# A change to a kernel

A Trainium2 kernel in Tile. Each change is traced through the code before it is run; then its result is given, and at the end why.

## The inputs

From the reference program:

~~~python
kernel_name = 'mk_adj_resnorm_d4_adj_256_8a2271'
~~~

The reference program's inputs, by name, type and shape:

~~~text
x: float32 [128, 64, 256]
adj: float32 [128, 64, 64]
nodemask: float32 [128, 64]
L0_gnn_W1: float32 [5, 256, 512]
L0_gnn_b1: float32 [5, 512]
L0_gnn_W2: float32 [5, 512, 256]
L0_gnn_b2: float32 [5, 256]
L0_gnn_fusion_w: float32 [5]
L1_gnn_W: float32 [256, 256]
L1_gnn_b: float32 [256]
L2_gnn_W: float32 [256, 256]
L2_gnn_conv_w: float32 [4]
L2_gnn_conv_b: float32 [1]
L3_gnn_weight: float32 [5, 256, 256]
L3_gnn_w_ih: float32 [768, 256]
L3_gnn_w_hh: float32 [768, 256]
L3_gnn_b_ih: float32 [768]
L3_gnn_b_hh: float32 [768]
~~~

## The kernel

This version passes the check below. Parts that the changes do not touch are left out, as marked.

~~~python
from contextlib import ExitStack, nullcontext
import numpy as np
import concourse.bass as bass
import concourse.tile as tile
from concourse import mybir
from concourse._compat import with_exitstack
F32 = mybir.dt.float32
AF = mybir.ActivationFunctionType
ALU = mybir.AluOpType
AX = mybir.AxisListType
PSUM = bass.MemoryType.PSUM
B, N, D, HID, L = 128, 64, 256, 512, 5
NG, NJ = 5, 25
GROUPS = [
# ... lines 15 to 20 left out
CB = 8
H = CB * N // 2
NCH = B // CB
NP = CB // 2
NE = 15
RUNS = [[(0, 25)], [(0, 9)], [(0, 1), (9, 6)], [(6, 3), (12, 3)], [(3, 3), (9, 3)]]
PER = [5, 14, 16, 21, 21]
TR = max(n * len(g) for n, g in zip(PER, GROUPS))
def kind(g, nb):
    return min(g, 3) + (g > 2 and nb < PER[g])
class Unit:
    def __init__(self, g, first):
        self.g, self.n = g, len(GROUPS[g])
        self.tiles = [(b, min(PER[g], B - b)) for b in range(first, min(B, first + 4 * PER[g]), PER[g])]
        self.rows = [nb * self.n for _, nb in self.tiles]
        self.off = [sum(self.rows[:t]) for t in range(len(self.tiles))]
        self.cols = sum(self.rows)
        self.b0, self.nb = first, sum(nb for _, nb in self.tiles)
        self.same, t = [], 0
        while t < len(self.tiles):
            nb = self.tiles[t][1]
            u = t + sum(m == nb for _, m in self.tiles[t:])
            self.same.append((slice(t, u), nb, nb * self.n, kind(g, nb)))
            t = u
UNITS = [Unit(g, b) for g in (1, 2, 3, 4, 0) for b in range(0, B, 4 * PER[g])]
NU = len(UNITS)
XP = 40
# ... lines 48 to 89 stand in the diff
def gnn_stack(
    ctx: ExitStack,
    tc: tile.TileContext,
    x: bass.AP,
    adj: bass.AP,
    maskT: bass.AP,
    w1: bass.AP,
    b1T: bass.AP,
# ... lines 98 to 110 left out
    c_ident: bass.AP,
    c_block0: bass.AP,
    c_eye0: bass.AP,
    out: bass.AP,
):
    nc = tc.nc
    wp = ctx.enter_context(tc.tile_pool(name="wp", bufs=1))
    small = ctx.enter_context(tc.tile_pool(name="small", bufs=4))
    keep = ctx.enter_context(tc.tile_pool(name="keep", bufs=1))
    pg = ctx.enter_context(tc.tile_pool(name="pg", bufs=5, space=PSUM))
    pt = ctx.enter_context(tc.tile_pool(name="pt", bufs=3, space=PSUM))
    dram = ctx.enter_context(tc.tile_pool(name="dram", bufs=1, space=bass.MemoryType.DRAM))
# ... lines 123 to 128 left out
    powers, evictions, relus, tanhs = [], [], [], []
# ... lines 130 to 139 left out
    def inv_sqrt(*a):
        return inv_sqrt_end(*inv_sqrt_begin(*a))
# ... lines 142 to 154 left out
        nb = None
        if "a" in by:
            nb = small.tile([128, NP], F32, name="nb")
            nc.vector.scalar_tensor_tensor(nb[:r, :n], mv[:r, :n, 0], -1.0, rs[:r, :n], op0=ALU.mult, op1=ALU.mult)
        return mv, rs, nb
    def norm_apply(y, mv, rs, nb, by="v", n=NP, r=128):
# ... lines 161 to 179 left out
    mhalf = wp.tile([128, NP], F32, name="mhalf")
    nc.vector.memset(mhalf, -0.5)
    xa = [dram.tile([min(XP, B - b), NJ, D], F32, name=f"xa{b}") for b in range(0, B, XP)]
    xb = dram.tile([B, N - NJ, D], F32, name="xb")
# ... lines 184 to 186 left out
    def psum0(name):
        taken[0] += 1
        if taken[0] % 8 < 5:
            return pg.tile([128, 512], F32, tag="pg", name=name)
        return psum(name)
    def load_adj(c):
        aB = keep.tile([128, NP, N], F32, name="aB", bufs=1)
        ac = adj[c * CB : (c + 1) * CB].rearrange("(p two) n m -> two n p m", two=2)
        for two in range(2):
            b = slice(two * N, (two + 1) * N)
            nc.sync.dma_start(Ab[b, :, b], ac[two])
        for two in range(2):
            for r in range(2):
                o = two * N + 32 * r
                for v in range(2):
                    nc.sync.dma_start(
                        aB[o : o + 32, :, 32 * v : 32 * v + 32], ac[two, 32 * v : 32 * v + 32, :, 32 * r : 32 * r + 32]
                    )
        adjs[c] = aB
    def load_x(c):
        xt = keep.tile([128, NP, D], F32, name="xt", bufs=5)
# ... lines 208 to 213 stand in the diff
        xts[c] = xt
    def halves(x):
        return lambda q, k: x[:, q, k * 128 : (k + 1) * 128]
    def gather(src, m, name, pool=keep, tag="ag", bufs=1):
        a = pool.tile([128, 2, NP * 128], F32, tag=tag, name=name, bufs=bufs)
        for k in range(2):
            p = psum("pa")
            for q in range(NP):
                nc.tensor.matmul(p[:, q * 128 : (q + 1) * 128], src(q, k), m[:, q, :], start=True, stop=True)
            with tc.high_priority():
# ... lines 224 to 229 stand in the diff
    poly0 = keep.tile([128, NP, 128], F32, name="poly0")
    def mid(c, first=False):
        aB = adjs.pop(c)
        A01 = keep.tile([128, NP, 128], F32, name="A01", bufs=4)
        with tc.issue_after(evictions[-1].ins) if first else nullcontext():
            aT = keep.tile([128, NP, N], F32, name="aT", bufs=1)
            nc.vector.transpose(aT, aB)
        with tc.issue_after(evictions[-1].ins) if first else nullcontext():
            nc.vector.tensor_scalar(A01, Ab, 0.0, None, op0=ALU.not_equal)
        if not first:
            yield
        rsum = small.tile([128, NP], F32, name="rsum")
        with tc.issue_after(evictions[-1].ins) if first else nullcontext():
            nc.vector.tensor_reduce(rsum, Ab, AX.X, ALU.add)
        rdeg = small.tile([128, NP], F32, name="rdeg")
        nc.vector.tensor_scalar(rdeg, rsum, 1.0, None, op0=ALU.add)
        root = inv_sqrt_begin(rdeg, NP, 128, "d1")
        rinv = small.tile([128, NP], F32, name="rinv")
        nc.vector.tensor_scalar(rinv, rsum, 1e-9, None, op0=ALU.add)
        nc.vector.reciprocal(rinv, rinv)
        nc.vector.tensor_scalar(rsum, rsum, 1e-9, None, op0=ALU.add)
        if not first:
            yield
        dg = keep.tile([128, NP, N], F32, name="dg", bufs=1)
# ... lines 254 to 257 left out
        nc.scalar.activation(poly, dg, AF.Identity, scale=cw[:, 2:3])
# ... lines 259 to 267 left out
        for two in range(2):
# ... lines 269 to 296 left out
        xt = xts.pop(c)
# ... lines 298 to 324 left out
        for u in range(NP // 2):
# ... lines 326 to 333 left out
            if not first:
                yield
            nc.vector.tensor_add(xt[:, 2 * u : 2 * u + 2, :], v, xt[:, 2 * u : 2 * u + 2, :])
        if not first:
            yield
        norm = norm_stats(xt)
        norm = norm_root(*norm)
        yield
        norm_apply(xt, *norm)
        state[c] = (xt, A01)
        yield
    def both(*gens):
        for g in gens:
            yield from g
    def const_later(src, shape, name):
        return const(src, shape, name, nc.gpsimd)
    ctx.enter_context(tc.manual_schedule(engines={mybir.EngineType.PE}))
    with ExitStack() as c0:
        w0 = c0.enter_context(tc.tile_pool(name="w0", bufs=1))
        work = c0.enter_context(tc.tile_pool(name="work0", bufs=1))
        W1, W2 = {}, {}
        F = w0.tile([128, 2, B, NE], F32, name="F")
        later = {}
# ... lines 357 to 375 stand in the diff
            if after == "later":
                later[i] = nodes
            else:
                with tc.issue_after(after.ins) if after else nullcontext():
                    nodes()
            loads[i] = a, xg
# ... lines 382 to 465 stand in the diff
            a = work.tile([TR, 4, NJ], F32, name="a", bufs=3)
            for ts, nb, _, _ in u.same:
# ... lines 468 to 474 stand in the diff
                    row += nb * m
            turned[i] = a
        def spread_out(i):
            u = UNITS[i]
            xg = loads.pop(i)[1]
            a = turned.pop(i)
            AT = work.tile([TR, 4, TR], F32, name="AT", bufs=4)
            for ts, nb, r, k in u.same:
                o, c, w = 0, 0, ts.stop - ts.start
                for _, m in RUNS[u.g]:
                    with tc.high_priority():
                        last = nc.vector.tensor_mul(
                            AT[:r, ts, o : o + nb * m].rearrange("p t (b n) -> p t b n", n=m),
                            a[:r, ts, None, c : c + m].to_broadcast([r, w, nb, m]),
                            block0[:r, None, k, o : o + nb * m].rearrange("p t (b n) -> p t b n", n=m)
                            .to_broadcast([r, w, nb, m]),
                        )
                    o, c = o + nb * m, c + m
                evictions.append(last)
            A[i] = AT, xg
        def aggregate(i):
            u = UNITS[i]
            AT, xg = A[i]
            ag0 = work.tile([128, 2, 512], F32, name="ag0", bufs=2)
            for ks in ((0, 1),) if not i else ((0,), (1,)):
                ps = [psum0("pa0") for _ in ks]
# ... lines 501 to 526 left out
        def factors0(g):
            w = work.tile([128, 4, 2, 128], F32, name="w7", bufs=2)
            v = W1[g].rearrange("p k (u j e) -> p k j u e", u=2, j=2)
            nc.gpsimd.tensor_add(w[:, 1], v[:, 0, 1], v[:, 1, 1])
            nc.gpsimd.tensor_sub(w[:, 3], v[:, 0, 0], v[:, 0, 1])
            nc.gpsimd.tensor_sub(w[:, 2], w[:, 1], v[:, 0, 0])
            nc.gpsimd.tensor_sub(w[:, 0], v[:, 1, 0], w[:, 2])
            F7[g] = lambda i, p: {
                1: v[:, 0, 0, p], 2: v[:, 1, 0, p], 4: v[:, 1, 1, p],
                3: w[:, 0, p], 5: w[:, 1, p], 6: w[:, 2, p], 7: w[:, 3, p],
            }[i]
# ... lines 538 to 541 left out
            t = work.tile([128, 4, 256], F32, name="t7", bufs=1)
# ... lines 543 to 579 left out
        def supports(i):
# ... lines 581 to 583 left out
            for v in range(0, len(u.tiles), 2):
                p = psum0("ps").rearrange("p (t d) -> p t d", t=2)
                ts = range(v, min(v + 2, len(u.tiles)))
# ... lines 587 to 602 left out
        def add(i):
            u = UNITS[i]
            AT, xg = A.pop(i)
# ... lines 606 to 619 left out
            return lambda: add_up(i, u, z, xg)
        def add_up(i, u, z, xg):
            if u.g < 2:
                zv = z[:, :, : u.cols].rearrange("p k (b n) -> p k b n", n=u.n)[:, :, :, : min(NE, u.n)]
                Fv = F[:, :, u.b0 : u.b0 + u.nb, : min(NE, u.n)]
                o = zv if u.g == 0 else Fv
                nc.vector.tensor_add(o, Fv, zv)
                Z[i] = z, xg
                return
            for ts, nb, r, _ in u.same:
                w, o = ts.stop - ts.start, 0
                b0 = u.tiles[ts.start][0]
                for f, m in RUNS[u.g]:
                    for k in range(2):
                        Fv = F[:, k, b0 : b0 + w * nb, f : f + m].rearrange("p (t b) n -> p t b n", t=w)
                        zv = z[:, k, u.off[ts.start] : u.off[ts.start] + w * r].rearrange("p (t c) -> p t c", t=w)
                        zv = zv[:, :, o : o + nb * m].rearrange("p t (b n) -> p t b n", n=m)
                        nc.vector.tensor_add(Fv, Fv, zv)
                    o += nb * m
        def turn_sum(i):
            yield
            z, xg = Z[i]
            zt = work.tile([128, 2, 16, 32], F32, name="zt", bufs=1)
# ... lines 643 to 652 stand in the diff
        def finish_turned(i):
            zr, xg = Z.pop(i)
            for v in range(0, 4, 2):
                nc.vector.tensor_add(xg[:u0, v : v + 2], zr[:u0, v : v + 2], xg[:u0, v : v + 2])
                yield
            def store():
                for t, (b, nb) in enumerate(UNITS[i].tiles):
                    nc.sync.dma_start(xa[b // XP][b % XP : b % XP + nb], xg[: u0, t, :])
            yield from pieces_of_norm(xg, 4, u0, store)
        def finish(i):
            u = UNITS[i]
            z, xg = Z.pop(i)
            for v in range(0, len(u.tiles), 2):
                p = psum0("pse").rearrange("p (t d) -> p t d", t=2)
                ts = range(v, min(v + 2, len(u.tiles)))
                for t in ts:
                    r = u.rows[t]
                    for k in range(2):
                        nc.tensor.transpose(
                            p[:r, t - v, k * 128 : (k + 1) * 128], z[:, k, u.off[t] : u.off[t] + r], ident
                        )
                yield
                r = u.rows[v]
                if u.rows[ts[-1]] == r:
                    nc.vector.tensor_add(xg[:r, v : v + len(ts), :], p[:r, : len(ts), :], xg[:r, v : v + len(ts), :])
                else:
                    for t in ts:
                        r = u.rows[t]
                        nc.vector.tensor_add(xg[:r, t, :], p[:r, t - v, :], xg[:r, t, :])
                yield
            for ts, _, r, _ in u.same:
# ... lines 684 to 690 stand in the diff
            t = keep.tile([128, NP, D], F32, tag="xt", name="xo", bufs=5)
            nc.sync.dma_start(t[:, :m], x[:, NJ + NP * i : NJ + NP * i + m, :])
            XO[i] = t[:, :m]
        def pieces_of_norm(y, n, r, store):
            st = small.tile([128, NP, 6], F32, name="st")
            mv = small.tile([128, NP, 2], F32, name="mv")
            for p in range(n):
                nc.vector.bn_stats(st[:r, p, :], y[:r, p, :])
                nc.vector.bn_aggr(mv[:r, p, :], st[:r, p, :])
                if p % 2 and p + 1 < n:
                    yield
            ve = small.tile([128, NP], F32, name="ve")
            nc.vector.tensor_scalar(ve[:r, :n], mv[:r, :n, 1], EPS_LN, None, op0=ALU.add)
            mv, rs, _ = norm_root(mv, ve, "v", n, r)
            yield
            for p in range(n):
                norm_apply(y[:, p : p + 1], mv[:, p : p + 1], rs[:, p : p + 1], None, "v", 1, r)
                if p % 2 and p + 1 < n:
                    yield
            store()
            yield
# ... lines 712 to 717 left out
        zero = keep.tile([128, 4, 512], F32, tag="NI", name="zero", bufs=1)[:, 0, :]
        nc.vector.memset(zero, 0.0)
        eye0 = w0.tile([TR, 5, NJ], F32, name="eye0")
        block0 = w0.tile([TR, 5, TR], F32, name="block0")
        nc.scalar.dma_start(eye0, c_eye0)
        load0(0)
        p = psum0("pw")
        for _ in range(WARM):
            nc.tensor.matmul(p, zero[:, :128], zero, start=True, stop=True)
        nc.scalar.dma_start(block0[:, 1:2], c_block0[:, 1:2])
        ident = const(c_ident, [128, 128], "ident", nc.scalar)
        load0(1, "later")
        warm = small.tile([128, 1], F32, name="warm")
        nc.scalar.activation(warm, mhalf[:, :1], AF.Relu)
        b1 = const(b1T, [128, NG * 4], "b1", nc.scalar, w0)
        b2c = const(b2.rearrange("g (k p) -> p (g k)", p=128), [128, NG * 2], "b2", nc.scalar, w0)
# ... lines 734 to 751 stand in the diff
                        p[:, j, :], wls[l][:, k, j * 128 : (j + 1) * 128], ih[:, q, k, :], start=k == 0, stop=k == 1
                    )
# ... lines 754 to 760 stand in the diff
            if todo and next(todo[0][1], todo) is todo:
                todo.pop(0)
        turns = [1, 2, 3, 4, 0]
        starts = [next(i for i, u in enumerate(UNITS) if u.g == g) for g in turns]
        g0 = next(i for i, u in enumerate(UNITS) if u.g == 0)
        written = ExitStack()
        free = {mybir.EngineType.Activation, mybir.EngineType.DVE, mybir.EngineType.Pool}
        for i in range(-2, NU + 1):
# ... lines 769 to 790 stand in the diff
            if g0 < i - 2 < NU - 2:
                fill.append(finish_turned(i - 2))
            if i - 1 in (g0, NU - 2, NU - 1):
                fill.append(finish(i - 1))
            elif g0 < i - 1 < NU - 2:
                fill.append(turn_sum(i - 1))
            todo += [(i, g) for g in fill]
            sums = lambda: None
            if i < 2:
# ... lines 800 to 808 stand in the diff
                    add(i - 1)()
                if i:
                    stage(aggregate, i + 1)
                stage(support, i)
                if not i:
                    aggregate(1)
            elif i < NU:
                sup = supports(i)
                for o in ORDER0[i - 2].split():
                    if o == "L":
                        stage(load_turned, i + 3, 3)
                        stage(load0, i + 3)
                    elif o == "X":
                        stage(spread_out, i + 2)
                    elif o == "P":
                        sums = add(i - 1)
                    elif o == "F":
                        sums()
                    elif o == "A":
                        stage(aggregate, i + 1)
                        if i + 1 < NU and "7" in ORDER0[i - 2]:
                            product, evict = hidden7(i + 1)
                    elif o == "H":
                        stage(hidden, i + 1)
                    elif o == "S":
                        next(sup, None)
                    elif o == "q":
                        advance()
                    elif o == "e":
                        next(early, None)
                    elif i + 1 < NU:
# ... lines 840 to 843 left out
                for _ in sup:
                    pass
            else:
                add(i - 1)()
                folds = [products(0, q) for q in range(3)]
            if i == NU:
                for _ in early:
                    pass
            if i in (g0 + 1, NU):
                while todo:
                    advance()
# ... lines 855 to 864 stand in the diff
                with tc.issue_after(powers[0].ins):
                    later[1]()
# ... lines 867 to 896 stand in the diff
                    nc.vector.tensor_reduce(fm, fw, AX.X, ALU.max, negate=True)
                    fe = small.tile([128, NG], F32, name="fe")
                    with tc.issue_after(relus[3].ins):
                        nc.scalar.activation(fe, fw, AF.Exp, bias=fm)
                    fs = small.tile([128, 1], F32, name="fs")
                    nc.vector.reduce_sum(fs, fe, axis=AX.X)
                    fr = small.tile([128, 1], F32, name="fr")
                    nc.vector.reciprocal(fr, fs)
                    gw = w0.tile([128, NG], F32, name="gw")
                    nc.vector.tensor_scalar(gw, fe, fr, None, op0=ALU.mult)
                    gb2 = w0.tile([128, NG, 2], F32, name="gb2")
                    nc.vector.tensor_mul(gb2, b2c.rearrange("p (g k) -> p g k", k=2), gw[:, :, None].to_broadcast([128, NG, 2]))
            elif i == 1:
                with tc.issue_after(powers[-1].ins):
                    for t in (Ab, AT1, poly0):
                        nc.gpsimd.memset(t, 0.0)
                    eyec = wp.tile([128, N], F32, name="eyec")
                    for two in range(2):
                        b = slice(two * N, (two + 1) * N)
                        nc.gpsimd.dma_start(eyec[b], c_ident[b, b])
                    cw = spread(conv_w, 4, "cw", eng=nc.gpsimd)
                    cb = spread(conv_b, 1, "cb", eng=nc.gpsimd)
                    l1bs = spread(l1b, D, "l1bs", eng=nc.gpsimd)
                    L1W = const_later(l1w.rearrange("(k p) e -> p k e", p=128), [128, 2, D], "L1W")
                    L2W = const_later(l2wT.rearrange("(k p) e -> p k e", p=128), [128, 2, D], "L2W")
# ... lines 922 to 925 left out
            elif i == 4:
                with tc.issue_after(evictions[5].ins):
                    nc.vector.tensor_add(brz, bih[:, 0:4], bhh[:, 0:4])
                ih = keep.tile([128, 4, 2, D], F32, tag="RZ", name="ih", bufs=2)
                wl = keep.tile([128, 4, 2, D], F32, tag="RZ", name="wl", bufs=2)
                wls = [wl[:, l] for l in range(4)] + [ih[:, 3]]
                moves = []
                for q in range(3):
                    moves.append((ih[:, q], wihT[:, q * D : (q + 1) * D].rearrange("(k p) e -> p k e", p=128)))
                for l in range(L):
                    if l:
                        wv = wlT[l].rearrange("(k p) (j a i) -> p k j a i", p=128, j=2, a=NP)
                        for k in range(2):
                            for j in range(2):
                                moves.append((wls[l][:, k].rearrange("p (a j i) -> p j a i", a=NP, j=2)[:, j], wv[:, k, j]))
# ... lines 941 to 949 stand in the diff
        for _ in early:
            pass
        written.close()
    work = ctx.enter_context(tc.tile_pool(name="work", bufs=1, reuse_waits="tile"))
    WHH = work.tile([128, 3, 7, 128], F32, name="WHH")
    V = [work.tile([128, 3, 7, 128], F32, name=f"V{l}") for l in range(L)]
    raw21 = []
    def factors(w):
        nc.vector.tensor_sub(w[:, :, 5, :], w[:, :, 4, :], w[:, :, 0, :])
        nc.vector.tensor_sub(w[:, :, 2, :], w[:, :, 1, :], w[:, :, 5, :])
    def fold():
        w21 = work.tile([128, 3, 128], F32, name="wh21")
        wv = whhT.rearrange("(k p) (q e) -> k p q e", p=128, q=3)
        nc.gpsimd.dma_start(w21, wv[0, :, :, 128:])
        raw21.append(w21[:, 2, :])
        for k in range(2):
            nc.gpsimd.dma_start(WHH[:, :, k, :], wv[k, :, :, :128])
        nc.gpsimd.dma_start(WHH[:, :, 3, :], wv[1, :, :, 128:])
        for l in range(L):
            for q in range(3):
                p = products(l, q) if l else folds[q]
                w = V[l][:, q]
                nc.scalar.copy(w[:, 0:2, :], p[:, :, 0:128])
                nc.scalar.copy(w[:, 3, :], p[:, 1, 128:256])
                if l == L - 1 and q == 2:
                    v21 = work.tile([128, 128], F32, name="v21")
                    nc.scalar.copy(v21, p[:, 0, 128:256])
# ... lines 977 to 988 stand in the diff
        nc.gpsimd.tensor_sub(t[:, 0:2, :], a[:, :, H:], a[:, 0, :].rearrange("p (s n) -> p s n", s=2))
        nc.gpsimd.tensor_sub(t[:, 2, :], a[:, 1, H:], t[:, 0, :])
        nc.gpsimd.tensor_sub(t[:, 3, :], a[:, 1, :H], t[:, 2, :])
        return t
    class Gates:
        def __init__(self, C, sides, name):
            self.C, self.sides, self.name = C, sides, name
# ... lines 996 to 1007 left out
        def bank(self, s):
            return pg.tile([128, 2, H], F32, tag="pg", name=f"p{s}{self.name}")
# ... lines 1010 to 1021 left out
        def sum(self, i):
            v = self.C[:, :, 1, H:] if i == 7 else self.C[:, :, 0, :H] if i == 2 else self.C[:, :, 0, H:]
            nc.vector.tensor_add(v, self.b if i == 2 else self.d, self.copies.pop({7: 7, 2: 1, 3: 6}[i]))
    class Chunk:
# ... lines 1026 to 1028 left out
        def transpose(self, src, k, name):
            p = psum(name)
            for q in range(NP):
                nc.tensor.transpose(p[:, q * 128 : (q + 1) * 128], src(q, k), ident)
            return p
# ... lines 1034 to 1067 left out
        def begin(self, name):
            if name == "rz":
                self.RZ = keep.tile([128, 2, 2, NP * 128], F32, tag="RZ", name="RZ", bufs=2)
# ... lines 1071 to 1152 left out
                p = pg.tile([128, 2, H], F32, tag="pg", name="pl")
# ... lines 1154 to 1189 left out
                nb = small.tile([128, NP], F32, name="nb")[:, :2]
# ... lines 1191 to 1204 left out
        def output(self):
# ... lines 1206 to 1216 left out
            mv, rs, _ = norm
            nb = small.tile([128, NP], F32, name="nb")
# ... lines 1219 to 1222 left out
        def close(self, norm=None):
            if self.c < NCH - 2:
                norm_apply(self.xt, *self.norm, "a")
            elif norm:
                mv, rs, _ = norm
                nb = small.tile([128, NP], F32, name="nb")
# ... lines 1229 to 1235 left out
    rows = []
    weights = fold()
    for c in (0, 1):
        for _ in range(4):
# ... lines 1240 to 1246 left out
    for _ in weights:
# ... lines 1248 to 1250 left out
    before = None
# ... lines 1252 to 1260 left out
    def step(s):
# ... lines 1262 to 1300 left out
        before = x
# ... lines 1302 to 1316 left out
    x.last = True
    x.keep_n = keep.tile([128, NP, D], F32, tag="xt", name="wz", bufs=5).rearrange("p q d -> p (q d)")
# ... lines 1319 to 1349 left out
def _constants():
    ident = np.eye(128, dtype=np.float32)
    block = np.zeros((TR, 5, TR), np.float32)
    eye = np.zeros((TR, 5, NJ), np.float32)
    for g, nb in [(0, PER[0]), (1, PER[1]), (2, PER[2]), (3, PER[3]), (3, B % PER[3])]:
        graph = np.concatenate([np.repeat(np.arange(nb), n) for _, n in RUNS[g]])
        local = np.concatenate(
            [sum(m for _, m in RUNS[g][:i]) + np.tile(np.arange(n), nb) for i, (_, n) in enumerate(RUNS[g])]
# ... lines 1358 to 1399 left out
~~~

## The check

Each version is built for the chip and then run in the instruction-level simulator with its race detector on. The run must end, and the outputs must be finite and agree with the reference within bounds. A version can fail by a data race, a semaphore race, a deadlock, NaN or inf, wrong values, a read of memory that it has not written, or a refusal by the build. The simulator fills memory that was never written with NaN and refuses most reads of bytes that still belong to an earlier tile. Tile gives a tile its slot at its first write; tiles of one tag take their slots in the order in which the code first writes them, while other ready work may be reordered; a deadlock over slots is found when the kernel is built.

## Change 1, to the kernel above

~~~diff
--- before.py
+++ after.py
@@ -48,42 +48,42 @@
 EPS_LN = 1e-5
 WARM = 4
 ORDER0 = """
-X P L A F S q 1 2 q S 6 b q 5 S q 7 q S g q 4 3 d c q q q q q
-X P L A F S q 1 2 q S 6 b q 5 S q 7 q S g q 4 3 d c q q q q q
-X P L A F S q 1 2 q S 6 b q 5 S q 7 q S g q 4 3 d c q q q q q
-X P L A F S q 1 2 q S 6 b q 5 S q 7 q S g q 4 3 d c q q q q q
-X P L A F S q 1 2 q S 6 b q 5 S q 7 q S g q 4 3 d c q q q q q
-X P L A F S q 1 2 q S 6 b q 5 S q 7 q S g q 4 3 d c q q q q q
-X P L A F S q 1 2 q S 6 b q 5 S q 7 q S g q 4 3 d c q q q q q
-X P L A F S q 1 2 q S 6 b q 5 S q 7 q S g q 4 3 d c q q q q q
-X P L A F S q 1 2 e q S 6 b q 5 S q 7 q S g e q 4 e 3 d c q q q e q e q
-X P L A F e S q 1 2 e q S 6 b q 5 e S q 7 q S g e q 4 e 3 d c q e q q e q q
-X P L A F e S q 1 2 e q S 6 b q 5 e S q 7 q S g e q 4 e 3 d c q e q q e q q
-X P L A F e S q 1 2 e q S 6 b q 5 e S q 7 q S g e q 4 e 3 d c q e q q e q q
-X P L A F e S q 1 2 e q S 6 b q 5 e S q 7 q S g e q 4 e 3 d c q e q q e q q
-X P L A F e S q 1 2 e q S 6 b q 5 e S q 7 q S g e q 4 e 3 d c q e q q e q q
+X q A P 1 q S L 2 6 5 b 7 S q g S F 3 4 c S d q
+X A S 1 2 q q 5 6 S L q q P 7 q S g q 4 F 3 q c S b q d
+X A P q q 1 q S q 6 S 2 q 5 L 7 S S b g q q q 4 d 3 F c q
+X A S q q 1 P 6 2 L 5 S q F 7 q S 4 d q g q 3 c b S q q
+A L 1 X q 2 q S 6 5 q 7 P F 4 q q q q q q q q S g d q S q b 3 q q S c
+A X q q P S q L q 1 q q 2 F q S 6 q q q 5 b q q S q q q 7 q S 4 g d 3 c q q
+X A 1 q S 2 q 6 5 q 7 P S L S q q 4 d g q q S F q q b q q q 3 q c
+X A S S 1 2 6 q 5 b 7 S P L g q q F S q 4 q 3 d c q
+X A P 1 2 F L e 6 q q 5 q S 7 q q S g b q q 4 e q q S q e d 3 S c e
+X A L P 1 F 2 e S S 6 e b e e e 5 7 S g q q 3 q S q e c q 4 d q e
+X A e P q 1 2 F S S 6 e e L 5 q q S 7 q b q e 4 g S q q 3 d q q c q e q q
+X A e e P 1 2 L F 6 S q q q q e q 5 S 7 q S g b q 3 q 4 q d c q S q e q
+X e A 1 S L 2 e P b e e F e 6 q q q S q 5 7 e 4 q g S q 3 q q c d e q q e q e q q e S e
+X A L e P 1 6 e q q e q q 2 S F q e b 5 7 q q 4 q S q S q e q g e 3 q q e q S d e c
 """.strip().split("\n")
 ORDERS = {
     "p": """
-u3 u4 R1 r1 t7 p R2 u7 l R5 h f0 f1 e R6 r6 d0 N1 A2 n1 N2 B2 p S2 N6 R7 X2 r7
-n6 T2 p N5 R4 y A7 U2 N7 S7 n7 p S4 R3 B7 A3 N4 S3 X7 d1 N3 B3 X3 X4 G p T4 T3
+t7 h u4 R1 u3 p l R2 u7 R5 r1 f0 f1 R6 d0 N1 r6 N2 n1 A2 e S2 B2 p R7 X2 N6 r7
+n6 T2 p A7 N5 R4 N7 S7 U2 n7 S4 p R3 N4 B7 A3 N3 S3 X7 d1 X4 B3 G p X3 T4 T3 y
 """,
     "8": """
-u4 l R1 R5 R2 t7 u3 f0 u7 e r1 R6 f1 N1 h p n1 p N2 d1 A2 r6 B2 N6 S2 d0 R7 N5
-r7 X2 p n6 A7 R4 N7 p y n7 R3 B7 S4 S7 N4 A3 T2 X7 X4 N3 S3 B3 X3 U2 p T4 G T3
+u4 t7 u3 R1 R5 p l f0 p u7 f1 h R2 d0 r1 R6 N1 n1 d1 N2 N6 p A2 r6 n6 S2 B2 y
+e R7 X2 N5 r7 A7 R4 N7 p n7 B7 S4 R3 N4 p S7 A3 X4 N3 B3 X7 S3 G X3 T2 p T3 U2
+T4
 """,
     "9": """
-u4 t7 l R1 R5 p R2 r1 u7 A2 u3 f0 h d0 R6 f1 p r6 p N1 d1 n1 N2 S2 B2 X2 R7 N6
-r7 N5 n6 T2 N7 A7 U2 y R4 n7 R3 p S4 S7 e B7 N4 A3 S3 G N3 p X7 X4 B3 X3 p T4
-T3
+t7 h R1 u4 R5 u3 r1 R2 A2 p u7 f0 R6 r6 d0 f1 N1 n1 N2 S2 l R7 r7 N6 n6 N5 B2 X2
+N7 A7 p d1 T2 R4 R3 p U2 S7 n7 e S4 y A3 B7 N4 S3 G N3 p X7 B3 X3 X4 T3 T4 p
 """,
     "0": """
-l u4 t7 u3 R1 u7 R5 f0 R2 r1 R6 f1 N1 A2 h n1 r6 N2 S2 N6 R7 n6 B2 y N5 r7 p X2
-N7 d0 T2 A7 n7 p B7 p e d1 U2 S7 R4 R3 A3 G S4 N4 p S3 N3 B3 X4 X3 T4 X7 T3
+t7 u4 h u3 u7 R1 R5 R2 r1 R6 f0 r6 f1 e N1 n1 A2 S2 N2 R7 N6 r7 n6 l B2 p N5 X2
+A7 N7 T2 d0 n7 R4 d1 p R3 B7 p S7 G S4 p A3 U2 N3 N4 B3 S3 X4 y X3 T3 X7 T4
 """,
     "1": """
-u4 p t7 u3 f0 R1 R2 u7 R5 h l r1 f1 R6 r6 N1 N2 e n1 A2 N6 d0 R7 S2 B2 n6 r7 N5
-p A7 N7 X2 n7 d1 T2 y p R4 B7 p R3 S7 A3 U2 S4 N3 B3 N4 S3 G X7 X3 X4 T4 T3 p
+p t7 R1 u7 u4 f0 u3 d0 R2 r1 R5 e A2 f1 R6 N1 n1 N2 r6 N6 n6 B2 p R7 S2 N5 r7 h
+l N7 n7 X2 y A7 T2 R4 R3 d1 p B7 p A3 U2 S7 N4 N3 S4 S3 B3 X4 G X3 T4 X7 T3 p
 """,
 }
 @with_exitstack
@@ -208,6 +208,8 @@
         b = c * CB
         for two in range(2):
             for o, m, v in ((0, NJ, xa[b // XP][b % XP : b % XP + CB]), (NJ, N - NJ, xb[b : b + CB])):
+                if o == 0 and c in direct:
+                    continue
                 nc.sync.dma_start(
                     xt[two * N + o : two * N + o + m], v.rearrange("(p two) n d -> two n p d", two=2)[two]
                 )
@@ -224,6 +226,7 @@
                 nc.scalar.copy(a[:, k, :], p)
         return a
     adjs, xts = {}, {}
+    direct = (0, 1)
     state = {}
     Ab = keep.tile([128, NP, 128], F32, name="Ab")
     AT1 = keep.tile([128, NP, 128], F32, name="AT1")
@@ -357,19 +360,18 @@
         loads, A, AG, HG, S2, Z, XO = {}, {}, {}, {}, {}, {}, {}
         def load0(i, after=None):
             u = UNITS[i]
-            qa = {0: [nc.sync, nc.scalar, nc.gpsimd, nc.sync], 1: [nc.sync, nc.scalar]}.get(i, [nc.sync])
+            qa = [nc.sync, nc.scalar, nc.gpsimd, nc.sync]
             qx = nc.gpsimd if i < 3 else nc.sync
-            a = work.tile([TR, 4, NJ], F32, name="a", bufs=3) if u.g == 1 else None
+            a = None if i else work.tile([TR, 4, NJ], F32, name="a", bufs=3)
             xg = work.tile([TR, 4, D], F32, name="xg", bufs=5)
-            w = u.n if u.g < 2 else NE
             runs = []
             for t, (b0, nb) in enumerate(u.tiles):
                 row = 0
                 for f, m in RUNS[u.g]:
                     runs.append((slice(row, row + nb * m), t, slice(b0, b0 + nb), slice(f, f + m)))
                     row += nb * m
-            for rows, t, b, f in runs if u.g == 1 else ():
-                qa[t % len(qa)].dma_start(a[rows, t, :w], adj[b, f, 0:w])
+            for rows, t, b, f in () if i else runs:
+                qa[t % len(qa)].dma_start(a[rows, t, : u.n], adj[b, f, 0 : u.n])
             def nodes():
                 for rows, t, b, f in runs:
                     qx.dma_start(xg[rows, t, :], x[b, f, :])
@@ -382,84 +384,63 @@
         def prep(i):
             u = UNITS[i]
             a, xg = loads.pop(i)
-            ae = work.tile([TR, 4, NJ], F32, name="ae", bufs=2)
+            ae = work.tile([TR, 4, NJ], F32, name="ae", bufs=1)
             A0 = work.tile([TR, 4, TR], F32, name="A0", bufs=1)
             AT = work.tile([TR, 4, TR], F32, name="AT", bufs=4)
             p = psum0("pT").rearrange("p (t n) -> p t n", t=4)
-            scale, last = [], evictions[-1] if evictions else None
-            for ts, nb, r, k in u.same:
-                w, c = ts.stop - ts.start, 0
-                step = w if i else 2
-                parts = [slice(t, min(t + step, ts.stop)) for t in range(ts.start, ts.stop, step)]
-                for f, m in [(0, u.n)] if u.g < 2 else RUNS[u.g]:
-                    with tc.issue_after(last.ins) if last else nullcontext():
-                        nc.vector.tensor_add(
-                            ae[:r, ts, c : c + m], a[:r, ts, f : f + m], eye0[:r, k, None, c : c + m].to_broadcast([r, w, m])
-                        )
-                    c += m
-                av = ae[:r, ts, : u.n]
-                deg = small.tile([TR, w], F32, name="deg")
-                nc.vector.tensor_reduce(deg[:r], av, AX.X, ALU.add)
-                dinv = inv_sqrt(deg[:r], w, r, "d0")
-                nc.vector.tensor_mul(av, av, dinv[:, :, None].to_broadcast([r, w, u.n]))
-                for ps in parts:
-                    o, c, n = 0, 0, ps.stop - ps.start
-                    for _, m in RUNS[u.g]:
-                        nc.vector.tensor_mul(
-                            A0[:r, ps, o : o + nb * m].rearrange("p t (b n) -> p t b n", n=m),
-                            ae[:r, ps, None, c : c + m].to_broadcast([r, n, nb, m]),
-                            block0[:r, None, k, o : o + nb * m].rearrange("p t (b n) -> p t b n", n=m)
-                            .to_broadcast([r, n, nb, m]),
-                        )
-                        o, c = o + nb * m, c + m
-                    for t in range(ps.start, ps.stop):
-                        nc.tensor.transpose(p[:r, t, :r], A0[:r, t, :r], ident[:r, :r])
-                    d = dinv[:, ps.start - ts.start : ps.stop - ts.start, None]
-                    scale.append((AT[:r, ps, :r], p[:r, ps, :r], d.to_broadcast([r, n, r])))
+            scale, (ts, nb, r, k) = [], u.same[0]
+            w, n = ts.stop - ts.start, u.n
+            nc.vector.tensor_add(ae[:r, ts, :n], a[:r, ts, :n], eye0[:r, k, None, :n].to_broadcast([r, w, n]))
+            av = ae[:r, ts, :n]
+            deg = small.tile([TR, w], F32, name="deg")
+            nc.vector.tensor_reduce(deg[:r], av, AX.X, ALU.add)
+            dinv = inv_sqrt(deg[:r], w, r, "d0")
+            nc.vector.tensor_mul(av, av, dinv[:, :, None].to_broadcast([r, w, n]))
+            for v in range(0, w, 2):
+                ps = slice(v, v + 2)
+                nc.vector.tensor_mul(
+                    A0[:r, ps, :r].rearrange("p t (b n) -> p t b n", n=n),
+                    ae[:r, ps, None, :n].to_broadcast([r, 2, nb, n]),
+                    block0[:r, None, k, :r].rearrange("p t (b n) -> p t b n", n=n).to_broadcast([r, 2, nb, n]),
+                )
+                for t in range(v, v + 2):
+                    nc.tensor.transpose(p[:r, t, :r], A0[:r, t, :r], ident[:r, :r])
+                scale.append((AT[:r, ps, :r], p[:r, ps, :r], dinv[:, ps, None].to_broadcast([r, 2, r])))
             for v in scale:
                 with tc.high_priority():
                     evictions.append(nc.vector.tensor_mul(*v))
             A[i] = AT, xg
-        def norm_all():
-            nc.vector.tensor_add(AL, AL, eye1[:, None, :].to_broadcast([128, 32, 32]))
-            roots = w0.tile([128, 3, 128], F32, name="roots")
-            deg, s, r = (roots[:, v] for v in range(3))
-            all_deg, deg = deg, deg.rearrange("p (g b) -> p g b", g=4)
-            seg = AU[:, 16:20, :].rearrange("p b n -> p (b n)").rearrange("p (b s) -> p b s", s=4)
-            nc.vector.tensor_reduce(seg, AL[:, :, 3:15].rearrange("p b (s m) -> p b s m", m=3), AX.X, ALU.add)
-            nc.vector.tensor_add(deg[:, 2, :], seg[:, :, 1], seg[:, :, 3])
-            nc.vector.tensor_add(deg[:, 3, :], seg[:, :, 0], seg[:, :, 2])
-            nc.vector.tensor_add(deg[:, 1, :], seg[:, :, 2], seg[:, :, 3])
-            nc.vector.tensor_add(deg[:, 1, :], deg[:, 1, :], AL[:, :, 0])
-            nc.vector.tensor_reduce(deg[:, 0, :], AL[:, :, 0:NJ], AX.X, ALU.add)
-            nc.vector.scalar_tensor_tensor(s, all_deg, 0.0, all_deg, op0=ALU.is_equal, op1=ALU.add)
-            return all_deg, s, r
-        def norm_root_of(g, all_deg, s, r):
-            v = slice(32 * max(g - 1, 0), 32 * max(g - 1, 0) + 32)
-            powers.append(nc.gpsimd.tensor_tensor(r[:, v], s[:, v], mhalf[:, :1].to_broadcast([128, 32]), ALU.pow))
-            nc.vector.scalar_tensor_tensor(s[:, v], all_deg[:, v], 0.0, r[:, v], op0=ALU.not_equal, op1=ALU.mult)
-            return s
-        def norm_group(g, dinv):
-            n, o = len(GROUPS[g]), 0
-            d = dinv.rearrange("p (g b) -> p g b", g=4)[:, max(g - 1, 0), :, None]
-            S = AS[len(nts) % 2]
-            nts[g] = []
+        def load_graphs(lo, hi):
+            nc.sync.dma_start(AL[:, lo:hi, :], adj[:, lo:hi, :])
+        def identity(lo, hi):
+            d = graphs[:, : NJ * (N + 1)].rearrange("p (i k) -> p i k", k=N + 1)[:, lo:hi, 0]
+            nc.vector.tensor_scalar(d, d, 1.0, None, op0=ALU.add)
+        def norm_group(g):
+            n, o = len(GROUPS[g]), sum(len(GROUPS[v]) ** 2 for v in range(g))
+            S, T = (r2[:, v, o : o + n * n].rearrange("p (i j) -> p i j", j=n) for v in range(2))
+            C = AL[:, :n, :n]
+            if g > 1:
+                C, at = S, []
+                for f, m in RUNS[g]:
+                    at.append((sum(k for _, k, _ in at), m, f))
+                for i, k, f in at:
+                    for j, m, e in at:
+                        nc.vector.tensor_copy(S[:, i : i + k, j : j + m], AL[:, f : f + k, e : e + m])
+            deg, s, r = (roots[:, v, g, :n] for v in range(3))
+            nc.vector.tensor_reduce(deg, C, AX.X, ALU.add)
+            nc.vector.scalar_tensor_tensor(s, deg, 0.0, deg, op0=ALU.is_equal, op1=ALU.add)
+            powers.append(nc.gpsimd.tensor_tensor(r, s, mhalf[:, :1].to_broadcast([128, n]), ALU.pow))
             yield
-            for f, m in RUNS[g]:
-                nc.vector.tensor_mul(S[:, :, f : f + m], AL[:, :, f : f + m], d.to_broadcast([128, 32, m]))
-            yield
-            nc.vector.transpose(AU.rearrange("p b n -> p (b n)"), S.rearrange("p b n -> p (b n)"))
-            yield
-            for f, m in RUNS[g]:
-                nc.vector.tensor_mul(S[:, :, o : o + m], AU[:, :, f : f + m], d.to_broadcast([128, 32, m]))
-                o += m
+            nc.vector.scalar_tensor_tensor(s, deg, 0.0, r, op0=ALU.not_equal, op1=ALU.mult)
+            nc.vector.tensor_mul(S, C, s[:, :, None].to_broadcast([128, n, n]))
+            turned_last = nc.vector.tensor_mul(T, S.rearrange("p i j -> p j i"), s[:, :, None].to_broadcast([128, n, n]))
+            nts[g], o = [], 0
             for f, m in RUNS[g]:
                 nt = dram.tile([B, m, n], F32, name=f"nt{g}{f}")
-                for v in range(4):
-                    nc.sync.dma_start(
-                        nt[32 * v : 32 * v + 32].rearrange("b j i -> j b i"), S[32 * v + f : 32 * v + f + m, :, :n]
-                    )
+                nc.sync.dma_start(nt, T[:, o : o + m, :])
                 nts[g].append(nt)
+                o += m
+            evictions.append(turned_last)
             yield
         def load_turned(i):
             u = UNITS[i]
@@ -468,7 +449,7 @@
                 row, b0 = 0, u.tiles[ts.start][0]
                 w = ts.stop - ts.start
                 for nt, (_, m) in zip(nts[u.g], RUNS[u.g]):
-                    nc.sync.dma_start(
+                    reads[i] = nc.sync.dma_start(
                         a[row : row + nb * m, ts, : u.n],
                         nt.rearrange("b m n -> (b m) n")[b0 * m : (b0 + w * nb) * m].rearrange("(t r) n -> r t n", t=w),
                     )
@@ -643,10 +624,12 @@
             nc.vector.transpose(zt.rearrange("p k b f -> p (k b f)"), z.rearrange("p k c -> p (k c)"))
             zd = dram.tile([512, D], F32, name="zd", bufs=2)
             zv = zd.rearrange("(b n) (k w f) -> w n k b f", n=32, k=2, w=4)
-            for v in range(4):
-                nc.sync.dma_start(zv[v], zt[32 * v : 32 * v + 32])
-            zr = work.tile([TR, 4, D], F32, name="zr", bufs=1)
-            nc.sync.dma_start(zr[: u0], zd[: 4 * u0].rearrange("(t r) d -> r t d", r=u0))
+            zr = work.tile([128, 4, D], F32, name="zr", bufs=1)
+            with tc.high_priority():
+                for v in range(4):
+                    nc.sync.dma_start(zv[v], zt[32 * v : 32 * v + 32])
+                for t in range(4):
+                    nc.sync.dma_start(zr[:, t, :], zd[t * u0 : t * u0 + 128])
             Z[i] = zr, xg
             yield
         u0 = PER[0] * NJ
@@ -684,7 +667,18 @@
                 def store():
                     for t in range(ts.start, ts.stop):
                         b, nb = u.tiles[t]
-                        nc.sync.dma_start(xa[b // XP][b % XP : b % XP + nb], xg[: u.rows[t], t, :])
+                        k = min(nb, max(0, len(direct) * CB - b))
+                        for v in range(k):
+                            c, w = divmod(b + v, CB)
+                            q, two = divmod(w, 2)
+                            with tc.high_priority():
+                                nc.sync.dma_start(
+                                    xts[c][two * N : two * N + NJ, q, :], xg[v * NJ : (v + 1) * NJ, t, :]
+                                )
+                        if k < nb:
+                            nc.sync.dma_start(
+                                xa[b // XP][b % XP + k : b % XP + nb], xg[k * NJ : u.rows[t], t, :]
+                            )
                 yield from pieces_of_norm(xg[:, ts], ts.stop - ts.start, r, store)
         def load_others(i):
             m = min(NP, N - NJ - NP * i)
@@ -734,18 +728,20 @@
         fw = spread(fusion_w, NG, "fw", w0, nc.scalar)
         def load_first(g):
             W1[g] = w0.tile([128, 2, HID], F32, name="W1", bufs=2)
-            nc.sync.dma_start(W1[g], w1[g].rearrange("(k p) e -> p k e", p=128))
+            with tc.high_priority() if g > 1 else nullcontext():
+                nc.sync.dma_start(W1[g], w1[g].rearrange("(k p) e -> p k e", p=128))
         def load_second(g):
             W2[g] = w0.tile([128, 4, D], F32, name="W2", bufs=2)
             nc.sync.dma_start(W2[g], w2[g].rearrange("(k p) e -> p k e", p=128))
         load_first(1)
-        nts, turned = {}, {}
-        r1 = keep.tile([128, 2, 1024], F32, tag="RZ", name="AL", bufs=2).rearrange("p s (b n) -> p s b n", b=32)
-        r2 = keep.tile([128, 2, 1024], F32, tag="RZ", name="AU", bufs=2).rearrange("p s (b n) -> p s b n", b=32)
-        AL, AU, AS = r1[:, 0], r1[:, 1], [r2[:, 0], r2[:, 1]]
-        eye1 = w0.tile([128, 32], F32, name="eye1")
+        nts, turned, reads = {}, {}, {}
+        graphs = keep.tile([128, 2048], F32, tag="RZ", name="AL", bufs=2)
+        AL = graphs[:, : NJ * N].rearrange("p (i j) -> p i j", j=N)
+        r2 = keep.tile([128, 2, 1024], F32, tag="RZ", name="AU", bufs=2)
+        roots = w0.tile([128, 3, NG, NJ], F32, name="roots")
+        load_graphs(0, 9)
         def products(l, q):
-            p = psum0("pf").rearrange("p (j e) -> p j e", j=2)
+            p = pg.tile([128, 512], F32, tag="pg", name="pf").rearrange("p (j e) -> p j e", j=2)
             for j in range(2):
                 for k in range(2):
                     nc.tensor.matmul(
@@ -754,7 +750,9 @@
             return p
         early = both(mid(0), mid(1))
         def stage(f, i, first=0):
-            if first <= i < NU:
+            if f is load0 and first:
+                load0(i, first)
+            elif first <= i < NU:
                 f(i)
         todo = []
         def advance():
@@ -769,22 +767,28 @@
             if i == 2:
                 written.enter_context(tc.manual_schedule(engines=free))
             if i == 1:
-                factors0(2)
+                with tc.issue_after(powers[-1].ins):
+                    factors0(2)
             if i == 0:
+                rest = [norm_group(g) for g in (2, 3, 4, 0)]
                 with tc.issue_after(evictions[-1].ins):
-                    roots = norm_all()
+                    identity(9, NJ)
+                    for g in rest:
+                        next(g)
+            for k in (2, 3, 4):
+                if i == starts[k - 1] - 1:
+                    load_first(turns[k])
+                if i == starts[k - 1]:
+                    load_second(turns[k])
             while todo and todo[0][0] < i - 1:
                 advance()
             fill = []
-            if 0 <= i < 4:
-                g = (2, 3, 4, 0)[i]
-                fill.append(norm_group(g, norm_root_of(g, *roots)))
             k = next((k for k in (2, 3, 4) if i == starts[k] - 2), 0)
             if k:
                 factors0(turns[k])
             for f, j in ((others, i), (load_others, i + 2)):
                 for o in range(10):
-                    if min(o + 1, 9) == j:
+                    if min(o + 1, 9) == j and i > -1:
                         v = f(o)
                         if f is others:
                             fill.append(v)
@@ -800,9 +804,10 @@
                 with tc.issue_after(evictions[-1].ins) if evictions else nullcontext():
                     while todo:
                         advance()
-                stage(load_turned, i + 3, 3)
+                if i:
+                    stage(load_turned, i + 3, 3)
                 if i >= 0:
-                    stage(load0, i + 3)
+                    stage(load0, i + 3, reads[2])
                 if i > 0:
                     stage(spread_out, i + 2)
                 if i > 0:
@@ -855,10 +860,22 @@
             if i == -1:
                 hidden(0)
                 with tc.issue_after(evictions[1].ins):
-                    prep(1)
+                    identity(0, 9)
+                    for _ in norm_group(1):
+                        pass
+                    load_turned(1)
+                    load_turned(2)
+                    spread_out(1)
             else:
-                if i <= 0:
-                    prep(i + 2)
+                if i < 0:
+                    prep(0)
+                if i == 0:
+                    with tc.issue_after(evictions[-1].ins):
+                        spread_out(2)
+                        for g in rest:
+                            for _ in g:
+                                pass
+                    load_turned(3)
                 if i < 2:
                     stage(hidden, i + 1)
             if i == -2:
@@ -867,30 +884,19 @@
                 nc.scalar.dma_start(block0[:, 2:3], c_block0[:, 2:3])
                 load_second(1)
                 load0(2, powers[0])
-                with tc.issue_after(powers[0].ins):
-                    nc.gpsimd.memset(r2, 0.0)
-                    for v in range(4):
-                        b = slice(32 * v, 32 * v + 32)
-                        nc.gpsimd.dma_start(eye1[b], c_ident[b, b])
-                for v in range(4):
-                    b = slice(32 * v, 32 * v + 32)
-                    nc.sync.dma_start(AL[b], adj[b, 0:32, 0:32].rearrange("b i j -> i b j"))
-                load_first(2)
             elif i == -1:
                 with tc.issue_after(powers[-1].ins):
                     nc.gpsimd.memset(F, 0.0)
-                load_second(2)
-                for ks in (slice(3, 5), slice(0, 1)):
-                    nc.sync.dma_start(block0[:, ks], c_block0[:, ks])
-            for k in (2, 3, 4):
-                if i == starts[k - 1] - 1:
-                    load_first(turns[k])
-                if i == starts[k - 1]:
-                    load_second(turns[k])
+                with tc.issue_after(reads[2].ins):
+                    load_graphs(9, NJ)
+                    load_first(2)
+                    load_second(2)
+                    load_others(0)
+                    for ks in (slice(3, 5), slice(0, 1)):
+                        nc.sync.dma_start(block0[:, ks], c_block0[:, ks])
             if i > 4:
-                with tc.issue_after(powers[-1].ins):
-                    for m in moves[3 * (i - 5) : 3 * (i - 4)]:
-                        nc.gpsimd.dma_start(*m)
+                for m in moves[3 * (i - 5) : 3 * (i - 4)]:
+                    nc.gpsimd.dma_start(*m)
             if i == 0:
                 with tc.issue_after(evictions[2].ins):
                     fm = small.tile([128, 1], F32, name="fm")
@@ -941,9 +947,10 @@
                     else:
                         moves.append((wls[l], wlT[l].rearrange("(k p) e -> p k e", p=128)))
             elif i == g0 - 1:
-                load_adj(0)
-            elif i == g0 + 1:
-                for c in (0, 1):
+                with tc.issue_after(reads[g0 - 2].ins):
+                    load_adj(0)
+            elif i == g0:
+                for c in direct:
                     load_x(c)
             elif i == g0 + 3:
                 load_adj(1)
@@ -977,12 +984,13 @@
                     raw21.append(v21)
                 nc.vector.tensor_add(w[:, 4, :], p[:, 0, 128:256], w[:, 3, :])
                 nc.vector.tensor_sub(w[:, 6, :], w[:, 0, :], p[:, 0, 128:256])
-                if q == 2:
+                if q == 2 and l:
                     factors(V[l])
-                if q == 2 and l == 0:
-                    nc.vector.tensor_add(WHH[:, :, 4, :], w21, WHH[:, :, 3, :])
-                    nc.vector.tensor_sub(WHH[:, :, 6, :], WHH[:, :, 0, :], w21)
-                    factors(WHH)
+                if l == 1 and q < 2:
+                    if q:
+                        nc.vector.tensor_add(WHH[:, :, 4, :], w21, WHH[:, :, 3, :])
+                        nc.vector.tensor_sub(WHH[:, :, 6, :], WHH[:, :, 0, :], w21)
+                    factors(WHH if q else V[0])
                 yield
     def sums(a, name):
         t = work.tile([128, 4, H], F32, tag="T" + name, name="T" + name, bufs=2)
~~~

### Trace

1. The diff, hunk by hunk.
- ORDER0 and ORDERS get new strings. Lines 15-20 and the later consumers of ORDERS are not shown.
- `load_x` skips the `xa` part for `c in direct`; `direct = (0, 1)` is new.
- `load0` loads `a` only for unit 0; `prep` is reduced to one uniform group.
- `norm_all`, `norm_root_of` and the old `norm_group` go. `load_graphs`, `identity` and a batch-on-partition `norm_group` replace them (`graphs`, `r2`, `roots`).
- `load_turned` records `reads[i]`. `turn_sum` loads `zr` as 128 partitions in four DMAs.
- `finish.store` writes the first 16 graphs straight into `xts`.
- `load_first`, `products` (tag `pg`), `stage` and the driver loop are altered; `load_x` moves from `g0 + 1` to `g0`; the `fold` factor order changes.

2. Units. PER = [5, 14, 16, 21, 21] and spans 4*PER give g1: 0, 56, 112; g2: 0, 64; g3: 0, 84; g4: 0, 84; g0: 0, 20, ..., 120. So NU = 16, `starts` = [0, 3, 5, 7, 9] and `g0` = 9. ORDER0 needs NU - 2 = 14 lines and has 14.

3. New `prep`. Only `prep(0)` is called, at i = -2. Unit 0 has four tiles of 14 graphs, hence one entry in `u.same`, w = 4. Two evictions follow, so `evictions[1]` at i = -1 exists. This closes by count.

4. Graph normalisation. `graphs` has 2048 columns; `AL` takes 25*64 = 1600. `identity` views 25*65 = 1625 columns, and its last diagonal element is 24*65 = 1560, inside `AL`. Rows 0-9 come from `load_graphs(0, 9)`, and group 1 reads `AL[:, :9, :9]`. Rows 9-25 are loaded at i = -1, and `identity(9, NJ)` plus the other groups follow at i = 0. Offsets in `r2` are 0, 625, 706, 755 and 791, ending at 827, below 1024. For g > 1, `C = S` is filled by copies over all run pairs before the reduction. Every element read has an earlier writer in the code.

5. Names used early. `reads[2]` is set by `load_turned(2)` at i = -1, before `issue_after(reads[2].ins)` in the same trip. `rest` is set at i = 0 before its use. `reads[g0 - 2]` = `reads[7]` is set by `L` at i = 4 and used at i = 8. `load_turned(3)` is called at i = 0 after group 2's `nts` exists.

6. `zr`. u0 = 125, and the last load is `zd[375 : 503]` of 512 rows. The four `zv[v]` stores fill all of `zd`. Rows 500-502 land on partitions 125-127 of `zr`, and `finish_turned` reads only `zr[:u0]`. Harmless.

7. Direct stores. Unit 9 has tiles at b = 0, 5, 10, 15 with five graphs each. k = 5, 5, 5, 1. For b = 15, one graph goes to `xts[1]` and four go to `xa[0][16:20]` from rows 25 to 125. The map q, two = divmod(w, 2) matches "(p two) n d -> two n p d". `finish(9)` enters `todo` at i = 10, so `xts` must exist by then, which explains why `load_x` moved to i = 9.

8. What else does `load_x` read? For every chunk it still reads `xb[b : b + CB]` with all N - NJ = 39 nodes. Those nodes come from `others(o)`, o = 0..9, each covering up to four nodes of all 128 graphs: `load_others` takes `x[:, NJ + NP * i : ...]`, so piece 9 is nodes 36-38 of `xb`. The body of `others` is left out, but its generator goes into `fill`, and nothing else shown supplies `xb`.

9. When are these pieces emitted? `if min(o + 1, 9) == j` with j = i puts `others(8)` and `others(9)` both in `fill` at i = 9. They are only queued in `todo`; each `q` advances the head by one `next`. Before the change `load_x` sat at i = 10, after `if i in (g0 + 1, NU): while todo: advance()`. At i = 9 no such drain runs, since g0 + 1 = 10.

10. Count the advances at i = 9. The line is ORDER0[7]: "X A S S 1 2 6 q 5 b 7 S P L g q q F S q 4 q 3 d c q". It holds six `q`. If `others` runs through `pieces_of_norm`, as its visible signature and the drain suggest, n = 4 gives a yield after p = 1, a yield after the root, a yield inside the apply loop, then `store()` and a yield. The store is emitted by the fourth `next`, and the fifth pops the generator. So `others(8)` uses five of the six, and `others(9)` (n = 3, same yields) gets one. Its store needs nine advances in all.

11. Could leftovers or another drain change that? The opening `while todo and todo[0][0] < i - 1` drains only tags below 8. Leftovers from i = 8 would only use up advances; there ORDER0[6] has 13 `q`, enough for `others(7)`. The other letters' shown branches do not advance `todo`; the four hidden lines handle the remaining product letters. So `load_x(0)` and `load_x(1)` are written before the store of `others(9)`.

12. Consequence. Tile takes dependencies in code order: the `load_x` read of `xb[0:16, 36:39]` precedes its only write, so the later store waits for the read (a write after read) rather than the reverse. That is ordered, hence no race, and not a cycle. The bytes of `xb` have never been written, so they hold NaN. The `load_x` reads for chunks 0 and 1 meet NaN in nodes 36-38 of `xb`, and `mid` would feed `xt` into its computation (lines partly left out), ending in `norm_stats(xt)`.

13. Remaining places. W1 for g = 3 is loaded at i = 2, after `hidden(2)` at i = 1; W2 for g = 3 at i = 3, after `support(2)` at i = 2. In `fold`, `factors(V[0])` moves to l = 1, q = 0 and `factors(WHH)` to q = 1, after WHH slots 4 and 6 are written. `xt` slots: the pieces for o = 8 and 9 plus two chunks make four of five.

14. Weighing. The one fault found is the moved `load_x`, which now precedes the last `xb` store in code order, on every schedule. Classes near it are a read of unwritten memory and NaN on the way; the DRAM tile is partly written and its unwritten bytes are NaN-filled, so NaN surfacing is the likelier report. The forecast is failure by NaN. The remaining doubt is the hidden body of `others`.

Verdict before the run: it produces NaN or inf (chance of passing: 14 in 100).

### Result

The version produced NaN or inf.

~~~text
NonfiniteError: xb_78 has 3072 nan elements, 7.6923076923076925%
~~~

## Trying a fix

Steps 8 to 12 found this fault. The message's 3072 elements are nodes 36-38 of four graphs, 4 * 3 * 256, out of 4 * 39 * 256 = 39936, or 7.69 percent. `others(9)` must be drained at `g0`, before `load_x`, while `finish(9)` still follows the allocation of `xts`.

~~~diff
--- before.py
+++ after.py
@@ -855,5 +855,5 @@
                 for _ in early:
                     pass
-            if i in (g0 + 1, NU):
+            if i in (g0, g0 + 1, NU):
                 while todo:
                     advance()
~~~

At i = 9 `todo` holds only `others(8)` and `others(9)`, so the drain writes the last `xb` store before `load_x` in the same trip. `finish(9)` then reaches its store within the ten `q` of i = 10, sooner than before and after `xts` exists. The `xt` slots are taken in the same order. Vector work moves earlier under the manual schedule, and a later fault in the direct stores or `fold` may have been hidden. Chance of passing: 77 in 100.

The patched version passed the check.

The pass confirms that the store of `others(9)` has to precede `load_x` in code order; the patched version was not run on a chip. The patch cures the fault and keeps `load_x` at `g0`. It gives up spreading the rest of `others(9)` over the products of i = 10. "`others(9)` must be drained at `g0`" is too strong: the `xb` DMAs could also follow the drain of `g0 + 1`. That `others` stores the pieces rests on left-out lines.

## Why change 1 failed

Dependencies follow code order, so a read of bytes that the code writes only later does not wait for that store and finds the fill. The rule comes from the stated NaN fill and the code's order. Before the change, `load_x` stood at `elif i == g0 + 1:`, after `while todo: advance()` of that trip. A chip would issue the same early read and take whatever HBM held (not run), so it would be harmed.

The trace in hindsight. The forecast of NaN was right. Steps 8 to 10 decided it and hold: the full 39-node read, the two pieces queued at i = 9, and the missing drain.

Steps 8, 10 and 11 leaned on the left-out body of `others`; the count of missing elements bears out that exactly piece 9 had not been stored. The message names `xb` itself, so the path through `mid` in step 12 was not needed. The patched version passed, so no second fault showed behind this one.

To carry over. When a load is moved to an earlier trip of a software pipeline, list every writer of all the bytes it reads, including pieces still queued in generators, and check that their stores come before the load in code order, whether a drain or enough single advances issue them.
